# A change to a kernel

A Trainium2 kernel in Tile. Each change is traced through the code before it is run; then its result is given, and at the end why.

## The inputs

From the reference program:

~~~python
kernel_name = 'mk_adaln_ffn_d2_seqx_r8_5d5998'
~~~

The reference program's inputs, by name, type and shape:

~~~text
x: float32 [64, 32, 512]
itok_B_8_3872: int32 [64]
itok_B_2_6: int32 [64]
L0_cond_log_dt: float32 [32]
L0_cond_C: float32 [32, 64, 2]
L0_cond_log_A_real: float32 [32, 64]
L0_cond_A_imag: float32 [32, 64]
L0_cond_D: float32 [32]
L0_ffn_weight: float32 [512, 512]
L0_ffn_lora_A: float32 [8, 512, 16]
L0_ffn_lora_B: float32 [8, 16, 512]
L0_ffn_gw1: float32 [32, 512]
L0_ffn_gb1: float32 [32]
L0_ffn_ln_gamma: float32 [32]
L0_ffn_ln_beta: float32 [32]
L0_ffn_gw2: float32 [8, 32]
L0_ffn_gb2: float32 [8]
L1_cond_W_gate: float32 [1376, 512]
L1_cond_W_up: float32 [1376, 512]
L1_cond_W_down: float32 [512, 1376]
L1_cond_A_gate: float32 [1, 16, 16, 512]
L1_cond_B_gate: float32 [1, 16, 1376, 16]
L1_cond_A_up: float32 [1, 16, 16, 512]
L1_cond_B_up: float32 [1, 16, 1376, 16]
L1_cond_A_down: float32 [1, 16, 16, 1376]
L1_cond_B_down: float32 [1, 16, 512, 16]
L1_ffn_gate_w: float32 [16, 512]
L1_ffn_w_gate_up: float32 [16, 256, 512]
L1_ffn_w_down: float32 [16, 512, 128]
L1_ffn_shared_w_gate_up: float32 [1024, 512]
L1_ffn_shared_w_down: float32 [512, 512]
~~~

## The kernel

This version passes the check below. Parts that the changes do not touch are left out, as marked.

~~~python
from contextlib import ExitStack
import numpy as np
import concourse.bass as bass
import concourse.tile as tile
from concourse import mybir
from concourse._compat import with_exitstack
F32 = mybir.dt.float32
I32 = mybir.dt.int32
AF = mybir.ActivationFunctionType
ALU = mybir.AluOpType
AX = mybir.AxisListType
PSUM = bass.MemoryType.PSUM
DRAM = bass.MemoryType.DRAM
P = 128
B, H, L = 64, 32, 512
NS = 64
TB, NTB = 512, 4
HB = TB // B
NC = L // P
NT = B * H // P
E0, R0, G0 = 8, 16, 32
CAP = int(3.0 * B * H / E0)
F, NF = 1376, 11
E1 = 16
NS1 = 4
NTE = 47
NA, NB = 16, 32
NQ = NA + NB
KW = 640
SLOT = 1536
GB = 8
NG, TG = B // GB, GB * H
HG = GB // 2
RK = 16
TW = HG * RK // 2
DW = L // 2 + 2 * TW
FP = NF * P
NJ = (NF + 1) // 2
NQ_A = NC + NJ
AW = 2 * RK * NQ_A
TWO_PI_HI = 6.28125
TWO_PI_LO = 2.0 * np.pi - 6.28125
LN2_HI = 0.693145751953125
LN2_LO = np.log(2.0) - 0.693145751953125
MAGIC = 12582912.0
EDGE = 3.1415925
C_ID, C_ONE, C_POS, C_L, C_R = 0, 128, 256, 304, 308
C_SGN, C_B1, C_B2, C_IOTA = 310, 311, 315, 319
C_OWN = 335
C_HALF = 339
NCONST = 355
D_UP, D_COL, D_TOK = 0, 128, 256
NDISP = 272
def _constants():
# ... lines 55 to 70 left out
    for at, phase in ((C_B1, p < NS), (C_B2, p >= NS)):
# ... lines 72 to 82 left out
    d[:, D_TOK : D_TOK + NT] = b // HG * P + h * HG + b % HG
    return c, d
@with_exitstack
def kernel_body(ctx: ExitStack, tc: tile.TileContext, a: dict, out: bass.AP):
    nc = tc.nc
    mm, tt, ts = nc.tensor.matmul, nc.vector.tensor_tensor, nc.vector.tensor_scalar
    stt, red = nc.vector.scalar_tensor_tensor, nc.vector.tensor_reduce
    const = ctx.enter_context(tc.tile_pool(name="const", bufs=1))
    keep = ctx.enter_context(tc.tile_pool(name="keep", bufs=1, side="right"))
    dram = ctx.enter_context(tc.tile_pool(name="dram", bufs=1, space=DRAM))
    ps_mm = ctx.enter_context(tc.tile_pool(name="ps_mm", bufs=2, space=PSUM))
    ps_td = ctx.enter_context(tc.tile_pool(name="ps_td", bufs=2, space=PSUM))
    ps_acc = ctx.enter_context(tc.tile_pool(name="ps_acc", bufs=4, space=PSUM))
    def bank(pool, name):
        return pool.tile([P, TB], F32, tag="bank", name=name)
    def over(x, n):
        return x.unsqueeze(2).to_broadcast([x.shape[0], x.shape[1], n])
    def rows(x, n):
        return x.unsqueeze(1).to_broadcast([x.shape[0], n, x.shape[1]])
    cst = const.tile([P, NCONST], F32, name="cst")
    s4 = const.tile([P, 5, H], F32, name="s4")
    nc.sync.dma_start(s4, a["s4"])
    nc.sync.dma_start(cst, a["cst"])
    dsk = const.tile([1, H], F32, name="dsk")
    nc.gpsimd.dma_start(dsk, a["dskip"])
    ints = const.tile([P, 2, B], I32, name="ints")
    nc.gpsimd.dma_start(ints[:, 0, :], a["length"].partition_broadcast(P))
    nc.gpsimd.dma_start(ints[:, 1, :], a["lora_idx"].partition_broadcast(P))
    row0 = const.tile([P, 3 * G0 + E0], F32, name="row0")
    nc.gpsimd.dma_start(row0, a["row0"].partition_broadcast(P))
    gw2 = const.tile([G0, E0], F32, name="gw2")
    nc.gpsimd.dma_start(gw2, a["gw2"])
    ag = const.tile([P, NC, G0 + P], F32, name="ag")
    nc.gpsimd.dma_start(ag, a["ag"])
    gw = const.tile([P, NC, E1], F32, name="gw")
    nc.gpsimd.dma_start(gw, a["gw"])
    ident = cst[:, C_ID : C_ID + P]
    ones = cst[:, C_ONE : C_ONE + P]
    def col(i):
        return cst[:, i : i + 1]
    def top2(v, oh, best, low, pool):
        t, n = v.shape[1], v.shape[2]
        iota = rows(cst[:, C_IOTA : C_IOTA + n], t)
        at = pool.tile([P, t], F32, tag="top_at", name="top_at")
        cand = pool.tile([P, t, n], F32, tag="top_cand", name="top_cand")
        rest = pool.tile([P, t, n], F32, tag="top_rest", name="top_rest")
# ... lines 129 to 137 left out
    xall = keep.tile([P, NC, H, B], F32, name="xall")
# ... lines 139 to 143 left out
    wl0 = first.enter_context(tc.tile_pool(name="wl0", bufs=1))
    w0 = wl0.tile([P, NC + 1, L], F32, name="w0")
    nc.sync.dma_start(w0, a["w0"])
    kpad = dram.tile([H, KW], F32, name="kpad")
    with tc.tile_pool(name="kgen", bufs=1, side="right") as kg:
        def small(name, n=H):
            return kg.tile([P, n], F32, name=name)
        def exp_parts(x, n, name):
            k, r, m = small(f"k_{name}", n), small(f"r_{name}", n), small(f"m_{name}", n)
            s = kg.tile([P, n], I32, name=f"s_{name}")
# ... lines 154 to 187 left out
        th = kg.tile([P, H, NQ], F32, name="th")
        kk = kg.tile([P, H, NQ], F32, name="kk")
        dec = kg.tile([P, H, NQ], F32, name="dec")
        sn1 = kg.tile([P, H, NQ], F32, name="sn1")
        sn2 = kg.tile([P, H, NA], F32, name="sn2")
        th3, k3, sn3 = (kg.tile([P, 2, H], F32, name=x) for x in ("th3", "k3", "sn3"))
# ... lines 194 to 197 left out
        HH = H // 2
        def angles(hs):
            tt(th[:, hs, :], over(im[:, hs], NQ), rows(pos, HH), ALU.mult)
            sine(sn1[:, hs, :], th[:, hs, :], kk[:, hs, :], C_B1)
            sine(sn2[:, hs, :], th[:, hs, 0:NA], kk[:, hs, 0:NA], C_B2)
            tt(sn1[:, hs, NA:NQ], sn1[:, hs, NA:NQ], dec[:, hs, NA:NQ], ALU.mult)
# ... lines 204 to 223 left out
        tt(t0, t0, t1, ALU.add)
        nc.vector.reciprocal(rden, t0)
        ts(rden, rden, 2.0, None, ALU.mult)
        p_re, q_im = small("p_re"), small("q_im")
# ... lines 228 to 236 left out
        zero = kg.tile([H, P - 1], F32, name="zero")
        nc.vector.memset(zero, 0.0)
        nc.gpsimd.dma_start(kpad[:, 0 : P - 1], zero)
        ksb = kg.tile([P, H, NB], F32, name="ksb")
        def kernels(g):
# ... lines 242 to 246 left out
            product = tt(wk, wk, dec[:, hs, 0:NA], ALU.mult)
            kp = bank(ps_mm, f"kp_{g}")
            for i in range(HH):
                mm(kp[:NA, i * NB : (i + 1) * NB], wk[:, i, :], sn1[:, g * HH + i, NA:NQ], start=True, stop=True)
            nc.vector.tensor_copy(ksb[:NA, hs, :], kp[:NA, :].rearrange("a (h b) -> a h b", b=NB))
            done = tt(ksb[0:1, hs, 0], ksb[0:1, hs, 0], dsk[:, hs], ALU.add)
            nc.gpsimd.dma_start(
                kpad[hs, P - 1 : P - 1 + L].rearrange("h (a b) -> a h b", b=NB), ksb[:NA, hs, :]
            )
            return product, done
        product, _ = kernels(0)
        with tc.issue_after(product.ins):
            angles(slice(HH, H))
        _, done = kernels(1)
    cond = ExitStack()
    wcond = cond.enter_context(tc.tile_pool(name="wcond", bufs=1, side="right"))
    lora = cond.enter_context(tc.tile_pool(name="lora", bufs=2, side="right"))
    wc = wcond.tile([P, NF, 2 * L], F32, name="wc")
    wn = wcond.tile([P, NF, 2, DW], F32, name="wn")
    intf = const.tile([P, 2, B], F32, name="intf")
    mlen = const.tile([P, NC, B], F32, name="mlen")
    row_a, row_b = const.tile([P, B], I32, name="row_a"), const.tile([P, 2, NG], I32, name="row_b")
    own = const.tile([P, 2, NG], I32, name="own")
    rows_f = const.tile([P, B + 2 * NG], F32, name="rows_f")
    nc.gpsimd.dma_start(own, a["lora_own"])
    with tc.issue_after(done.ins):
        nc.vector.tensor_copy(intf, ints)
        for j in range(NC):
            ts(mlen[:, j, :], intf[:, 0, :], col(C_L + j), None, ALU.is_gt)
    def table_rows():
        ts(rows_f[:, 0:B], intf[:, 1, :], float(P), col(C_L), ALU.mult, ALU.add)
        nc.vector.tensor_copy(row_a, rows_f[:, 0:B])
        nc.vector.tensor_copy(rows_f[:, B:], own.rearrange("p k g -> p (k g)"))
        ts(rows_f[:, B:], rows_f[:, B:], float(RK), col(C_R), ALU.mult, ALU.add)
        nc.vector.tensor_copy(row_b.rearrange("p k g -> p (k g)"), rows_f[:, B:])
    def adapters(g):
        wa = lora.tile([P, GB, AW], F32, tag="wa", name=f"wa_{g}", bufs=1)
        for b in range(GB):
            at = bass.IndirectOffsetOnAxis(ap=row_a[:, g * GB + b : g * GB + b + 1], axis=0)
            last = nc.gpsimd.indirect_dma_start(wa[:, b, :], None, a[f"la{b // HG}"], at)
        wb = lora.tile([P, 2 * FP], F32, tag="wb", name=f"wb_{g}")
        wd = lora.tile([P, L], F32, tag="wd", name=f"wd_{g}")
        with tc.issue_after(last.ins):
            for which in range(2):
                at = bass.IndirectOffsetOnAxis(ap=row_b[:, which, g : g + 1], axis=0)
                nc.gpsimd.indirect_dma_start(wb[:, which * FP : (which + 1) * FP], None, a[f"lb{which}"], at)
            at = bass.IndirectOffsetOnAxis(ap=row_b[:, 0, g : g + 1], axis=0)
            nc.gpsimd.indirect_dma_start(wd, None, a["ld"], at)
        return wa.rearrange("p b (i q) -> p b i q", q=NQ_A), wb, wd
    x1d = dram.tile([NTB, P, NC, TB], F32, name="x1d")
    with tc.tile_pool(name="l0", bufs=1) as l0, tc.tile_pool(name="l0b", bufs=2) as l0b:
        hg = l0.tile([P, NT, G0], F32, name="hg")
        tmp = [l0.tile([P, 4, P], F32, name=f"tmp_{tb}") for tb in range(NTB)]
        for tb in range(NTB):
            yT = l0b.tile([P, NC, TB], F32, tag="yT", name=f"yT_{tb}")
            for hl in range(HB):
                h = tb * HB + hl
                if h % 2 == 0:
                    g = l0b.tile([P, 2, L], F32, tag="g", name=f"g_{h}", bufs=3)
                    load = nc.sync.dma_start(
                        g, bass.AP(tensor=kpad.tensor, offset=kpad.offset + h * KW, ap=[[1, P], [KW, 2], [1, L]])
                    )
                    if 4 <= h // 2 < 4 + NF:
                        j = h // 2 - 4
                        with tc.issue_after(load.ins):
                            nc.sync.dma_start(wc[:, j, :], a["cw"][j])
                            nc.sync.dma_start(wn[:, j, :, TW : TW + L // 2], a["cn"][j])
                y = bank(ps_mm, f"y_{h}")
                cols = slice(hl * B, (hl + 1) * B)
                for d in range(NC):
                    mm(
                        y[:, d * B : NC * B],
                        g[:, h % 2, d * P : (d + 1) * P],
# ... lines 320 to 324 left out
            if tb == 1:
                with tc.issue_after(kept.ins):
                    table_rows()
                got = [adapters(0)]
            for i in range(4):
                n = tb * 4 + i
                gt = bank(ps_td, f"gt_{n}")
                for c in range(NC):
                    mm(
                        gt[:, 0 : G0 + P],
                        yT[:, c, i * P : (i + 1) * P],
# ... lines 336 to 339 left out
                tt(hg[:, n, :], gt[:, 0:G0], row0[:, 0:G0], ALU.add)
                nc.scalar.copy(tmp[tb][:, i, :], gt[:, G0 : G0 + P])
            for o in range(NC):
                ps = bank(ps_acc, f"main_{tb}_{o}")
                for c in range(NC):
                    mm(
                        ps,
                        w0[:, c, o * P : (o + 1) * P],
# ... lines 348 to 352 left out
        mu, var, rstd, nw = (l0.tile([P, NT], F32, name=x) for x in ("mu", "var", "rstd", "nw"))
        sq = l0b.tile([P, TB], F32, tag="tw", name="sq").rearrange("p (n g) -> p n g", g=G0)
# ... lines 355 to 360 left out
        nc.scalar.activation(rstd, var, AF.Sqrt)
        nc.vector.reciprocal(rstd, rstd)
        tt(nw, rstd, rstd, ALU.mult)
        tt(nw, nw, var, ALU.mult)
# ... lines 365 to 369 left out
        ts(hg, hg, 0.0, None, ALU.max)
        gp = bank(ps_mm, "gates")
        for tb in range(NTB):
            tr = bank(ps_td, f"hgT_{tb}")
            for i in range(4):
                nc.tensor.transpose(tr[:G0, i * P : (i + 1) * P], hg[:, tb * 4 + i, :], ident)
            hT = l0b.tile([P, TB], F32, tag="tw", name=f"hT_{tb}")
            nc.vector.tensor_copy(hT[:G0], tr[:G0, :])
            for i in range(4):
                n = tb * 4 + i
                mm(gp[:, n * E0 : (n + 1) * E0], hT[:G0, i * P : (i + 1) * P], gw2, start=True, stop=True)
        gates = l0.tile([P, NT, E0], F32, name="gates_sb")
        tt(gates, gp[:, 0 : NT * E0].rearrange("p (n e) -> p n e", e=E0), rows(row0[:, 3 * G0 :], NT), ALU.add)
        oh, best = l0.tile([P, 2, NT, E0], F32, name="oh0"), l0.tile([P, 2, NT], F32, name="best0")
        top2(gates, oh, best, -1e30, l0)
        sg = l0.tile([P, 2, NT], F32, name="sg0")
        tt(sg[:, 1, :], best[:, 1, :], best[:, 0, :], ALU.subtract)
        nc.scalar.activation(sg[:, 1, :], sg[:, 1, :], AF.Exp)
        ts(sg[:, 0, :], sg[:, 1, :], 1.0, None, ALU.add)
        nc.vector.reciprocal(sg[:, 0, :], sg[:, 0, :])
        tt(sg[:, 1, :], sg[:, 1, :], sg[:, 0, :], ALU.mult)
        cn = bank(ps_mm, "counts")
        for n in range(NT):
            mm(cn[:, 0 : 2 * E0], ones, oh[:, :, n, :], start=(n == 0), stop=(n == NT - 1))
        allowed = l0.tile([P, 2, E0], F32, name="allowed")
        ts(
# ... lines 396 to 405 left out
        wgt = l0.tile([P, NT * E0], F32, name="wgt")
        tt(wgt, oh[:, 0, :, :].rearrange("p n e -> p (n e)"), oh[:, 1, :, :].rearrange("p n e -> p (n e)"), ALU.add)
        for tb in range(NTB):
            flat = tmp[tb].rearrange("p i (e r) -> p (i e) r", r=R0)
            tt(flat, flat, over(wgt[:, tb * 4 * E0 : (tb + 1) * 4 * E0], R0), ALU.mult)
            tr = bank(ps_td, f"tmpT_{tb}")
            for i in range(4):
                nc.tensor.transpose(tr[:, i * P : (i + 1) * P], tmp[tb][:, i, :], ident)
            tw = l0b.tile([P, TB], F32, tag="tw", name=f"tw_{tb}")
            nc.scalar.copy(tw, tr)
            for o in range(NC):
                ps = bank(ps_acc, f"lora_{tb}_{o}")
                mm(ps, w0[:, NC, o * P : (o + 1) * P], tw, start=True, stop=True)
                tt(xT[tb][:, o, :], xT[tb][:, o, :], ps, ALU.add)
            nc.gpsimd.dma_start(x1d[tb], xT[tb])
    first.close()
    zd = dram.tile([NT * P, L], F32, name="zd")
    yd = dram.tile([NTE * P, L], F32, name="yd")
    wshared = ctx.enter_context(tc.tile_pool(name="wshared", bufs=1))
    sw = [wshared.tile([P, SLOT], F32, name=f"sw_{j}") for j in range(NS1)]
    for j in range(NS1):
        nc.sync.dma_start(sw[j], a["sw"][j])
    glu = ctx.enter_context(tc.tile_pool(name="glu", bufs=2))
    rt = ctx.enter_context(tc.tile_pool(name="rt", bufs=1))
    disp = rt.tile([P, NDISP], F32, name="disp")
    nc.gpsimd.dma_start(disp, a["disp"])
    lg = rt.tile([P, NT, E1], F32, name="lg")
    oh = rt.tile([P, 2, NT, E1], F32, name="oh")
    best, shr = rt.tile([P, 2, NT], F32, name="best"), rt.tile([P, 2, NT], F32, name="shr")
    mx, sm = rt.tile([P, NT], F32, name="mx"), rt.tile([P, NT], F32, name="sm")
    both = rt.tile([P, NT, E1], F32, name="both")
    posi = rt.tile([P, 2, NT], I32, name="posi")
    tok = rt.tile([P, NTE + 1], I32, name="tok")
    of_tile = rt.tile([1, NTE + 1], I32, name="of_tile")
    zT = xT
    NE = NT * E1
    def logits(q):
        lp = bank(ps_td, f"lp_{q}")
        for c in range(NC):
            mine = xall[:, c, :, q * 16 : (q + 1) * 16]
            mm(lp[:E1, :], gw[:, c, :], mine, start=(c == 0), stop=(c == NC - 1))
        lt = glu.tile([P, TB], F32, tag="si", name=f"lt_{q}")[:E1, :]
        nc.scalar.copy(lt, lp[:E1, :])
        return lt
    def by_tokens(q, lt):
        lp = bank(ps_td, f"lpt_{q}")
        for n in range(NTB):
            nc.tensor.transpose(lp[:, n * E1 : (n + 1) * E1], lt[:, n * P : (n + 1) * P], ident[:E1, :E1])
        to = lg[:, q * NTB : (q + 1) * NTB, :]
        nc.vector.tensor_copy(to, lp[:, 0 : NTB * E1].rearrange("p (n e) -> p n e", e=E1))
    def chosen(q):
        ns = slice(q * NTB, (q + 1) * NTB)
# ... lines 458 to 461 left out
        red(sm[:, ns], x, AX.X, ALU.add)
        nc.vector.reciprocal(sm[:, ns], sm[:, ns])
        tt(x, x, over(sm[:, ns], E1), ALU.mult)
        top2(x, o, b, -2.0, rt)
        tt(sm[:, ns], b[:, 0, :], b[:, 1, :], ALU.add)
        nc.vector.reciprocal(sm[:, ns], sm[:, ns])
        tt(shr[:, :, ns], b, rows(sm[:, ns], 2), ALU.mult)
        tt(both[:, ns, :], o[:, 0, :, :], o[:, 1, :, :], ALU.add)
    def gate_up(ps, tb, j, which, cs=range(NC), bs=slice(0, B)):
        to = ps.rearrange("p (h b) -> p h b", b=B)[:, :, bs]
        for c in cs:
            i = which * L + c * P
            mine = xall[:, c, tb * HB : (tb + 1) * HB, bs]
            mm(to, sw[j][:, i : i + P], mine, start=(c == 0), stop=(c == NC - 1))
    by_hand = {mybir.EngineType.PE, mybir.EngineType.DVE, mybir.EngineType.Activation}
    ordered, l1s = ExitStack(), ExitStack()
    ordered.enter_context(tc.manual_schedule(engines=by_hand))
    l1 = l1s.enter_context(tc.tile_pool(name="l1c", bufs=2))
    rdm = [l1.tile([P, GB * RK], F32, name=f"rdm_{half}", bufs=1) for half in range(2)]
    for half in range(2):
        nc.vector.memset(rdm[half], 0.0)
    def columns(g, j):
        lo = j // NJ * RK
        src = got[g][0][:, :, lo : lo + RK, NC + j % NJ].rearrange("p (h s b) r -> p s h b r", h=2, s=2)
        for half in range(2):
            at = half * (TW + L // 2)
            to = wn[:, j, :, at : at + TW].rearrange("p s (b r) -> p s b r", r=RK)
            nc.vector.tensor_copy(to, src[:, :, half])
    def batches(g, c, half=None):
        lo, n = (g * GB, GB) if half is None else (g * GB + half * HG, HG)
        return xall[:, c, :, lo : lo + n]
    def gathered_down(g):
        wr = l1.tile([P, 2, NC, P], F32, tag="wr", name=f"wr_{g}", bufs=1)
        for half in range(2):
            src = got[g][0][:, half * HG : (half + 1) * HG, :, 0:NC].rearrange("p b i c -> p c b i")
            nc.scalar.copy(wr[:, half].rearrange("p c (b i) -> p c b i", b=HG), src)
        return wr
    def ranks(g, wr):
        ps = bank(ps_td, f"r_{g}")
        for half in range(2):
            for c in range(NC):
                mm(
                    ps[:, half * P : (half + 1) * P],
                    wr[:, half, c, :],
# ... lines 506 to 509 left out
        r = l1.tile([P, 2, TG], F32, tag="r", name=f"rs_{g}")
# ... lines 511 to 519 left out
    def features(half):
        return slice(TW, DW - TW) if half == 0 else slice(0, L // 2)
    class Group:
        def __init__(self, g):
            self.g = g
            self.zp = [[bank(ps_acc, f"zp_{g}_{half}_{s}") for s in range(2)] for half in range(2)]
        def down(self, j, at):
            for half in range(2):
                lo = half * TW
                for s in range(2):
                    mm(
                        self.zp[half][s][:, 0 : DW - TW],
                        at[:, half, :],
                        wn[:, j, s, lo : lo + DW - TW],
                        start=(j == 0),
                        stop=(j == NF - 1),
                    )
        def own(self):
# ... lines 538 to 547 left out
            self.zt = [l1.tile([P, L], F32, tag="zt", name=f"zt_{self.g}_{half}", bufs=3) for half in range(2)]
# ... lines 549 to 552 left out
        def turn_own(self):
            ps = bank(ps_td, f"rdt_{self.g}")
            for half in range(2):
                nc.tensor.transpose(ps[:, half * P : (half + 1) * P], rdm[half], ident)
            self.rd = l1.tile([P, 2 * P], F32, tag="rd", name=f"rd_{self.g}")
            nc.scalar.copy(self.rd, ps[:, 0 : 2 * P])
        def adapt(self):
            for half in range(2):
                zl = bank(ps_td, f"zl_{self.g}_{half}")
                mm(zl, self.rd[:, half * P : (half + 1) * P], got[self.g][2], start=True, stop=True)
                zt = self.zt[half]
                tt(zt, zt, zl, ALU.add)
                n = self.g * 2 + half
                nc.sync.dma_start(zd[n * P : (n + 1) * P, :], zt)
        def turn(self):
            for half in range(2):
                ps = bank(ps_td, f"ztp_{self.g}_{half}")
                for c in range(NC):
                    nc.tensor.transpose(ps[:, c * P : (c + 1) * P], self.zt[half][:, c * P : (c + 1) * P], ident)
                lo = self.g * GB + half * HG
                copy = (nc.vector.tensor_copy, nc.scalar.copy)[half]
                copy(xall[:, :, :, lo : lo + HG], ps.rearrange("p (c h b) -> p c h b", c=NC, b=HG))
    for j in range(NF):
        columns(0, j)
    r = ranks(0, gathered_down(0))
    past = None
    for g in range(NG):
        wa, wb, wd = got[g]
        this = Group(g)
        before = None
        for j in range(NF):
            ps = bank(ps_mm, f"gu_{g}_{j}")
            for which in range(2):
                half = ps[:, which * TG : (which + 1) * TG]
                for c in range(NC):
                    i = which * L + c * P
                    mm(half, wc[:, j, i : i + P], batches(g, c), start=(c == 0), stop=False)
                if which == 0 and j == 0 and past is not None:
                    past.turn_own()
                i = which * FP + j * P
                mm(half, wb[:, i : i + P], r[:, which, :], start=False, stop=True)
            si = glu.tile([P, TB], F32, tag="si", name=f"si_{g}_{j}")[:, 0:TG]
            nc.scalar.activation(si, ps[:, 0:TG], AF.Silu)
            at = glu.tile([P, TB], F32, tag="at", name=f"at_{g}_{j}")[:, 0:TG]
            at = at.rearrange("p (k t) -> p k t", k=2)
            tt(
                at.rearrange("p k (h b) -> p h k b", b=HG),
                si.rearrange("p (h k b) -> p h k b", k=2, b=HG),
                ps[:, TG : 2 * TG].rearrange("p (h k b) -> p h k b", k=2, b=HG),
                ALU.mult,
            )
            if past is not None:
                if j == 0:
                    past.adapt()
# ... lines 607 to 611 left out
            if j == 2 and g + 1 < NG:
                got.append(adapters(g + 1))
            if before is not None:
                this.down(j - 1, before)
            before = at
# ... lines 617 to 632 left out
        past = this
    acc, pools, wall, places = [], [], [], []
    wide = ExitStack()
    def shared(tb, behind=None, midway=None, hooks=None, first=None):
        op = []
        hooks = hooks or {}
        def done(*step):
            if step in hooks:
                hooks[step]()
        def down(j, at):
            if j == 0:
                op.extend(bank(ps_acc, f"op_{tb}_{o}") for o in range(NC))
            for o in range(NC):
                i = 2 * L + o * P
                mm(op[o], sw[j][:, i : i + P], at, start=(j == 0), stop=(j == NS1 - 1))
            done("down", j)
        before = None
        for j in range(NS1):
            if j == 0 and first is not None:
                pair = first()
            else:
                banks = ps_mm if hooks else (ps_mm, ps_td)[j % 2]
                pair = []
                for which in range(2):
                    pair.append(bank(banks, f"sgu_{tb}_{j}_{which}"))
                    gate_up(pair[-1], tb, j, which)
                    if which == 0:
                        done("gate", j)
            si = glu.tile([P, TB], F32, tag="si", name=f"ssi_{tb}_{j}")
            nc.scalar.activation(si, pair[0], AF.Silu)
            at = glu.tile([P, TB], F32, tag="at", name=f"sat_{tb}_{j}")
            product = tt(at, si, pair[1], ALU.mult)
            if j == 0:
                x1 = pools[tb // 2].tile([P, NC, TB], F32, tag="acc", name=f"x1_{tb}")
                nc.sync.dma_start(x1, x1d[tb])
                acc.append(x1)
            done("up", j)
            if behind is not None:
                with tc.issue_after(product.ins):
                    behind(j)
            if before is not None:
                down(j - 1, before)
            before = at
            if j == 1 and midway is not None:
                midway()
        down(NS1 - 1, before)
        for o in range(NC):
            tt(x1[:, o, :], x1[:, o, :], op[o], ALU.add)
    def begun():
        pair = [bank(ps_mm, f"sgu_0_0_{which}") for which in range(2)]
        there, last = slice(0, B - 16), slice(B - 16, B)
        gate_up(pair[0], 0, 0, 0, bs=there)
# ... lines 685 to 689 left out
        past.adapt()
        cond.close()
        wbig = wide.enter_context(tc.tile_pool(name="wbig", bufs=1, side="right"))
        wall.append(wbig.tile([P, E1, SLOT], F32, name="wall"))
        for e in range(E1):
            nc.sync.dma_start(wall[0][:, e, :], a["xw"][e])
        gate_up(pair[1], 0, 0, 1, range(3, NC), there)
        past.turn()
        l1s.close()
        pools.append(ctx.enter_context(tc.tile_pool(name="early", bufs=2)))
        lt = logits(NG // 2 - 1)
        gate_up(pair[0], 0, 0, 0, bs=last)
        gate_up(pair[1], 0, 0, 1, bs=last)
        by_tokens(NG // 2 - 1, lt)
        return pair
    routing = ExitStack()
    def summed(x, n, step):
        pad, s, k = n // 2 * step, 1, 0
        while s < n:
            d = s * step
            tt(x[:, 1 - k, pad:], x[:, k, pad:], x[:, k, pad - d : pad + n * step - d], ALU.add)
            s, k = 2 * s, 1 - k
        return x[:, k, pad:]
    class Places:
        def __init__(self):
            rw = routing.enter_context(tc.tile_pool(name="rtw", bufs=1))
            self.rb = routing.enter_context(tc.tile_pool(name="rtb", bufs=2))
            self.cum = rw.tile([P, 2, NE // 2 + NE], F32, name="cum")
            self.tot, self.place = rw.tile([P, NE], F32, name="tot"), rw.tile([P, NT, E1], F32, name="place")
            self.cut = rw.tile([P, 2, E1 // 2 + E1], F32, name="cut")
            self.ntl, self.base = rw.tile([P, E1], F32, name="ntl"), rw.tile([P, E1], F32, name="base")
            self.pos, self.til, self.off = (rw.tile([P, 2, NT], F32, name=x) for x in ("pos", "til", "off"))
            self.owner = rw.tile([1, NTE + 1], F32, name="owner")
            nc.vector.memset(self.cum[:, :, 0 : NE // 2], 0.0)
            nc.vector.memset(self.cut[:, :, 0 : E1 // 2], 0.0)
            self.made = []
        def counts(self):
            flat = both.rearrange("p n e -> p (n e)")
            ahead, total = bank(ps_td, "ahead"), bank(ps_td, "total")
            mm(total[:, 0:NE], ones, flat, start=True, stop=True)
            mm(ahead[:, 0:NE], disp[:, D_UP : D_UP + P], flat, start=True, stop=True)
            cum, cut, ntl, base, place = self.cum, self.cut, self.ntl, self.base, self.place
            nc.vector.tensor_copy(self.tot, total[:, 0:NE])
            nc.vector.tensor_copy(cum[:, 0, NE // 2 :], total[:, 0:NE])
            upto = summed(cum, NT, E1)
            ts(ntl, upto[:, NE - E1 :], 1.0 / P, (P - 1.0) / P - 0.5 + 0.5 / P, ALU.mult, ALU.add)
            ts(ntl, ntl, MAGIC, MAGIC, ALU.add, ALU.subtract)
            nc.vector.tensor_copy(cut[:, 0, E1 // 2 :], ntl)
            self.ends = summed(cut, E1, 1)
            tt(base, self.ends, ntl, ALU.subtract)
            ts(base, base, float(P), None, ALU.mult)
            pf = place.rearrange("p n e -> p (n e)")
            tt(pf, upto, self.tot, ALU.subtract)
            tt(pf, pf, ahead[:, 0:NE], ALU.add)
            tt(place, place, rows(base, NT), ALU.add)
        def positions(self):
            pos, til, off, place = self.pos, self.til, self.off, self.place
            for k in range(2):
                tt(oh[:, k, :, :], oh[:, k, :, :], place, ALU.mult)
                red(pos[:, k, :], oh[:, k, :, :], AX.X, ALU.add)
            nc.vector.tensor_copy(posi, pos)
            ts(til, pos, 1.0 / P, -0.5 + 0.5 / P, ALU.mult, ALU.add)
            ts(til, til, MAGIC, MAGIC, ALU.add, ALU.subtract)
            stt(off, til, -float(P), pos, ALU.mult, ALU.add)
        def owners(self):
            past = self.cum[0:1].rearrange("p k n -> p (k n)").rearrange("p (t e) -> p t e", e=E1)
            at = disp[0:1, D_COL : D_COL + NTE + 1]
            tt(past, over(at, E1), rows(self.ends[0:1, :], NTE + 1), ALU.is_ge)
            red(self.owner, past, AX.X, ALU.add)
            ts(self.owner, self.owner, E1 - 1.0, None, ALU.min)
            nc.vector.tensor_copy(of_tile, self.owner)
        def one_hot(self, i):
            k, ns = i % 2, slice(i // 2 * 4, i // 2 * 4 + 4)
            at_row = self.rb.tile([P, 4, P], F32, tag="at_row", name=f"at_row_{i}")
            at = disp[:, D_COL : D_COL + P]
            tt(at_row, rows(at, 4), over(self.off[:, k, ns], P), ALU.is_equal)
            in_tile = self.rb.tile([P, 4, NTE + 1], F32, tag="in_tile", name=f"in_tile_{i}")
            tt(in_tile, rows(at[:, 0 : NTE + 1], 4), over(self.til[:, k, ns], NTE + 1), ALU.is_equal)
            ids = disp[:, D_TOK + i // 2 * 4 : D_TOK + i // 2 * 4 + 4]
            tt(in_tile, in_tile, over(ids, NTE + 1), ALU.mult)
            self.made.append((at_row, in_tile))
        def listed(self, i):
            if i == 0:
                self.held = bank(ps_td, "held")
            for n in range(4):
                at_row, in_tile = self.made[i]
                mm(
                    self.held[:, 0 : NTE + 1],
                    at_row[:, n, :],
                    in_tile[:, n, :],
                    start=(i == 0 and n == 0),
                    stop=(i == NQ_L - 1 and n == 3),
                )
            if i == NQ_L - 1:
                nc.vector.tensor_copy(tok, self.held[:, 0 : NTE + 1])
    NQ_L = 2 * NT // 4
    def begin_places():
        chosen(NG // 2 - 1)
        places.append(Places())
    def listing(i):
        def both_engines():
            if i < NQ_L:
                places[0].one_hot(i)
            if i > 0:
                places[0].listed(i - 1)
        return both_engines
    hooks = {
        ("up", 0): begin_places,
        ("down", 0): lambda: places[0].counts(),
        ("up", 2): lambda: (places[0].positions(), places[0].owners()),
        ("up", 3): listing(0),
    }
    shared(0, hooks=hooks, first=begun)
    steps = [("gate", 0), ("up", 0), ("gate", 1), ("up", 1), ("down", 0), ("gate", 2), ("up", 2), ("down", 1)]
    shared(1, hooks={s: listing(i + 1) for i, s in enumerate(steps)})
    routing.close()
    ordered.close()
    wflat = wall[0].rearrange("p e s -> p (e s)")
    with tc.tile_pool(name="ex", bufs=2) as ex:
        def gathered(t):
            zr = ex.tile([P, L], F32, tag="zr", name=f"zr_{t}", bufs=3)
            nc.gpsimd.indirect_dma_start(
                zr, None, zd[:, :], bass.IndirectOffsetOnAxis(ap=tok[:, t : t + 1], axis=0)
            )
            return zr
        def turned(t, zr):
            ps = bank(ps_td, f"zrp_{t}")
            for c in range(NC):
                nc.tensor.transpose(ps[:, c * P : (c + 1) * P], zr[:, c * P : (c + 1) * P], ident)
            x = ex.tile([P, NC, P], F32, tag="zx", name=f"zx_{t}")
            nc.scalar.copy(x.rearrange("p c t -> p (c t)"), ps)
            return x
        def gated(t, x):
            start = nc.tensor.snap(nc.tensor.value_load(of_tile[0:1, t : t + 1], min_val=0, max_val=E1 - 1) * SLOT)
            ps = bank(ps_mm, f"egu_{t}")
            for c in range(NC):
                mm(ps[:, 0:256], x[:, c, :], wflat[:, bass.ds(start + c * 256, 256)], start=(c == 0), stop=(c == NC - 1))
            si = ex.tile([P, P], F32, tag="esi", name=f"esi_{t}")
            nc.scalar.activation(si, ps[:, 0:P], AF.Silu)
            at = ex.tile([P, P], F32, tag="eat", name=f"eat_{t}")
            tt(at, si, ps[:, P : 2 * P], ALU.mult)
            return start, at
        def flipped(t, at):
            ps = bank(ps_acc, f"eap_{t}")
            nc.tensor.transpose(ps[:, 0:P], at, ident)
            x = ex.tile([P, P], F32, tag="eax", name=f"eax_{t}")
            nc.vector.tensor_copy(x, ps[:, 0:P])
            return x
        def lowered(t, start, x):
            ps = bank(ps_acc, f"ey_{t}")
            mm(ps, x, wflat[:, bass.ds(start + 1024, L)], start=True, stop=True)
            y = ex.tile([P, L], F32, tag="ey", name=f"eys_{t}")
            nc.vector.tensor_copy(y, ps)
            nc.sync.dma_start(yd[t * P : (t + 1) * P, :], y)
        x = turned(0, gathered(0))
        late = None
        for t in range(NTE):
            start, at = gated(t, x)
            if t + 1 < NTE:
                x = turned(t + 1, gathered(t + 1))
            if late is not None:
                lowered(*late)
            late = (t, start, flipped(t, at))
        lowered(*late)
    wide.close()
    pools.append(ctx.enter_context(tc.tile_pool(name="late_acc", bufs=2, side="right")))
    with tc.tile_pool(name="fin", bufs=NT) as fin:
        order = [q * NTB + tb for tb in range(NTB) for q in range(NTB)]
        pairs = []
        for n in order:
            g = [fin.tile([P, L], F32, tag=f"g{k}", name=f"g{k}_{n}", bufs=(NT, 4)[k]) for k in range(2)]
            for k in range(2):
                nc.gpsimd.indirect_dma_start(
                    g[k], None, yd[:, :], bass.IndirectOffsetOnAxis(ap=posi[:, k, n : n + 1], axis=0)
                )
            pairs.append(g)
        def weighed(lo, hi):
            for i in range(lo, hi):
                n, g = order[i], pairs[i]
                ts(g[0], g[0], shr[:, 0, n : n + 1], None, ALU.mult)
                stt(g[0], g[1], shr[:, 1, n : n + 1], g[0], ALU.mult, ALU.add)
        cuts = (0, 0, 4, 7, 10, 13, NT)
        shared(2, behind=lambda j: weighed(cuts[j], cuts[j + 1]))
        def routed():
            for tb in range(NTB):
                for o in range(NC):
                    ps = bank((ps_mm, ps_td)[o % 2], f"moe_{tb}_{o}")
                    by_head = ps.rearrange("p (h b) -> p h b", b=B)
                    for q in range(4):
                        src = pairs[tb * 4 + q][0][:, o * P : (o + 1) * P]
                        nc.tensor.transpose(by_head[:, :, q * 2 * GB : (q + 1) * 2 * GB], src, ident)
                    tt(acc[tb][:, o, :], acc[tb][:, o, :], ps, ALU.add)
                    if tb < NTB - 1:
                        nc.sync.dma_start(out[tb, :, o, :], acc[tb][:, o, :])
        shared(3, behind=lambda j: weighed(cuts[4 + j], cuts[5 + j]) if j < 2 else None, midway=routed)
        for o in range(NC):
            nc.sync.dma_start(out[3, :, o, :], acc[3][:, o, :])
def _layout(v):
    n = {k: np.asarray(x) for k, x in v.items()}
    def chunks(w, reverse=False):
        w = w.reshape(NC, P, -1)
        return (w[:, ::-1] if reverse else w).transpose(1, 0, 2)
    def reversed_cols(w):
        return w.reshape(w.shape[0], -1, P)[:, :, ::-1].reshape(w.shape)
    a = dict(zip(("cst", "disp"), _constants(), strict=True))
    x = n["x"].reshape(B, NTB, HB, NC, P)[..., ::-1]
    a["xT"] = x.transpose(1, 4, 3, 2, 0).reshape(NTB, P, NC, TB)
# ... lines 897 to 912 left out
    def padded(w):
        return np.concatenate([w, np.zeros((NF * P - F, w.shape[1]), w.dtype)]).reshape(NF, P, -1)
    cw = []
    for name in ("W_gate", "W_up"):
        w = padded(n[f"L1_cond_{name}"]).reshape(NF, P, NC, P)[..., ::-1]
        cw.append(w.transpose(0, 3, 2, 1).reshape(NF, P, L))
    a["cw"] = np.concatenate(cw, 2)
    a["cn"] = padded(n["L1_cond_W_down"].T).reshape(NF, P, 2, L // 2)
    def by_row(w, nk):
        return w.reshape(E1, RK, nk, P).transpose(0, 3, 1, 2)
    la = [by_row(n[f"L1_cond_{x}"][0].reshape(E1, RK, NC, P)[..., ::-1], NC) for x in ("A_gate", "A_up")]
    wide = ((0, 0), (0, 0), (0, FP - F))
    dn = by_row(np.pad(n["L1_cond_A_down"][0], wide), NF)
    dn = np.concatenate([dn, np.zeros_like(dn[..., :1])], 3)
    for half in range(2):
        t = [np.concatenate([la[half ^ k], dn[..., k * NJ : (k + 1) * NJ]], 3) for k in range(2)]
        a[f"la{half}"] = np.concatenate(t, 2).reshape(E1 * P, AW)
    for which, x in enumerate(("B_gate", "B_up")):
        a[f"lb{which}"] = np.pad(n[f"L1_cond_{x}"][0].transpose(0, 2, 1), wide).reshape(E1 * RK, FP)
    a["ld"] = n["L1_cond_B_down"][0].transpose(0, 2, 1).reshape(E1 * RK, L)
    def whole(gu, dn):
        return gu.reshape(2, P, NC, P), reversed_cols(dn.T)
    sgu = n["L1_ffn_shared_w_gate_up"].reshape(2, NC, P, L)
    sdn = n["L1_ffn_shared_w_down"]
    sw = []
    for s in range(NS1):
        gu, dn = whole(sgu[:, s], sdn[:, s * P : (s + 1) * P])
        sw.append(np.concatenate([gu.transpose(3, 0, 2, 1).reshape(P, 2 * L), dn], 1))
# ... lines 941 to 948 left out
def kernel(**inputs):
# ... lines 950 to 953 left out
    for name, x in _layout(inputs).items():
        arrays[f"in_{name}"] = x
        aps[name] = nc.dram_tensor(f"in_{name}", x.shape, mybir.dt.from_np(x.dtype), kind="ExternalInput").ap()
    out = nc.dram_tensor("out", (NTB, P, NC, TB), F32, kind="ExternalOutput").ap()
# ... lines 958 to 963 left out
~~~

## The check

Each version is built for the chip and then run in the instruction-level simulator with its race detector on. The run must end, and the outputs must be finite and agree with the reference within bounds. A version can fail by a data race, a semaphore race, a deadlock, NaN or inf, wrong values, a read of memory that it has not written, or a refusal by the build. The simulator fills memory that was never written with NaN and refuses most reads of bytes that still belong to an earlier tile. Tile gives a tile its slot at its first write; tiles of one tag take their slots in the order in which the code first writes them, while other ready work may be reordered; a deadlock over slots is found when the kernel is built. The race detector takes semaphore waits and drains, with what follows from them, as order. Queue order serves between TensorE's matmuls and transposes, except in the row-tile case below; on another engine it does not order a compute instruction's write after an earlier compute instruction's read, whatever the distance. It also counts as data races, when nothing orders them, two engines on one PSUM bank and 32-partition quadrant, reads included; two matmuls from different row tiles of one tiling mode into one bank and quadrant; and two Pool instructions in which different Q7 cores both read or both write the same 16 partitions, the cores being counted from each operand's start partition. A wait on an engine's compute instruction covers its earlier compute instructions. Most reads of SBUF or PSUM bytes last written under another tensor's name are refused, padding included.

## Change 1, to the kernel above

~~~diff
--- before.py
+++ after.py
@@ -24,6 +24,7 @@
 E1 = 16
 NS1 = 4
 NTE = 47
+NTU = 42
 NA, NB = 16, 32
 NQ = NA + NB
 KW = 640
@@ -294,8 +295,13 @@
             nc.gpsimd.indirect_dma_start(wd, None, a["ld"], at)
         return wa.rearrange("p b (i q) -> p b i q", q=NQ_A), wb, wd
     x1d = dram.tile([NTB, P, NC, TB], F32, name="x1d")
+    yd = dram.tile([NTE * P, L], F32, name="yd")
     with tc.tile_pool(name="l0", bufs=1) as l0, tc.tile_pool(name="l0b", bufs=2) as l0b:
         hg = l0.tile([P, NT, G0], F32, name="hg")
+        none = l0.tile([P, L], F32, name="none")
+        nc.gpsimd.memset(none, 0.0)
+        for t in range(NTU, NTE):
+            nc.gpsimd.dma_start(yd[t * P : (t + 1) * P, :], none)
         tmp = [l0.tile([P, 4, P], F32, name=f"tmp_{tb}") for tb in range(NTB)]
         for tb in range(NTB):
             yT = l0b.tile([P, NC, TB], F32, tag="yT", name=f"yT_{tb}")
@@ -420,7 +426,6 @@
             nc.gpsimd.dma_start(x1d[tb], xT[tb])
     first.close()
     zd = dram.tile([NT * P, L], F32, name="zd")
-    yd = dram.tile([NTE * P, L], F32, name="yd")
     wshared = ctx.enter_context(tc.tile_pool(name="wshared", bufs=1))
     sw = [wshared.tile([P, SLOT], F32, name=f"sw_{j}") for j in range(NS1)]
     for j in range(NS1):
@@ -658,6 +663,7 @@
                     gate_up(pair[-1], tb, j, which)
                     if which == 0:
                         done("gate", j)
+            done("products", j)
             si = glu.tile([P, TB], F32, tag="si", name=f"ssi_{tb}_{j}")
             nc.scalar.activation(si, pair[0], AF.Silu)
             at = glu.tile([P, TB], F32, tag="at", name=f"sat_{tb}_{j}")
@@ -758,6 +764,7 @@
             red(self.owner, past, AX.X, ALU.add)
             ts(self.owner, self.owner, E1 - 1.0, None, ALU.min)
             nc.vector.tensor_copy(of_tile, self.owner)
+            nc.vector.tensor_copy(of_tile[:, NTE : NTE + 1], self.ends[0:1, E1 - 1 : E1])
         def one_hot(self, i):
             k, ns = i % 2, slice(i // 2 * 4, i // 2 * 4 + 4)
             at_row = self.rb.tile([P, 4, P], F32, tag="at_row", name=f"at_row_{i}")
@@ -793,6 +800,62 @@
             if i > 0:
                 places[0].listed(i - 1)
         return both_engines
+    def gathered(t):
+        zr = pool_of[0].tile([P, L], F32, tag="zr", name=f"zr_{t}", bufs=3)
+        nc.gpsimd.indirect_dma_start(
+            zr, None, zd[:, :], bass.IndirectOffsetOnAxis(ap=tok[:, t : t + 1], axis=0)
+        )
+        return zr
+    def turned(t, zr):
+        ps = bank(ps_td, f"zrp_{t}")
+        for c in range(NC):
+            nc.tensor.transpose(ps[:, c * P : (c + 1) * P], zr[:, c * P : (c + 1) * P], ident)
+        x = pool_of[0].tile([P, NC, P], F32, tag="zx" if mm_of[0] is ps_mm else "zr", name=f"zx_{t}", bufs=2 if mm_of[0] is ps_mm else 3)
+        nc.scalar.copy(x.rearrange("p c t -> p (c t)"), ps)
+        return x
+    def gated(t, x):
+        start = nc.tensor.snap(nc.tensor.value_load(of_tile[0:1, t : t + 1], min_val=0, max_val=E1 - 1) * SLOT)
+        ps = bank(mm_of[0], f"egu_{t}")
+        for c in range(NC):
+            mm(ps[:, 0:256], x[:, c, :], wall[0].rearrange("p e s -> p (e s)")[:, bass.ds(start + c * 256, 256)], start=(c == 0), stop=(c == NC - 1))
+        si = pool_of[0].tile([P, P], F32, tag="esi", name=f"esi_{t}")
+        nc.scalar.activation(si, ps[:, 0:P], AF.Silu)
+        at = pool_of[0].tile([P, P], F32, tag="eat", name=f"eat_{t}")
+        tt(at, si, ps[:, P : 2 * P], ALU.mult)
+        return start, at
+    def flipped(t, at):
+        ps = bank(acc_of[0], f"eap_{t}")
+        nc.tensor.transpose(ps[:, 0:P], at, ident)
+        x = pool_of[0].tile([P, P], F32, tag="eax", name=f"eax_{t}")
+        nc.vector.tensor_copy(x, ps[:, 0:P])
+        return x
+    def lowered(t, start, x):
+        ps = bank(acc_of[0], f"ey_{t}")
+        mm(ps, x, wall[0].rearrange("p e s -> p (e s)")[:, bass.ds(start + 1024, L)], start=True, stop=True)
+        y = pool_of[0].tile([P, L], F32, tag="ey", name=f"eys_{t}")
+        nc.vector.tensor_copy(y, ps)
+        nc.sync.dma_start(yd[t * P : (t + 1) * P, :], y)
+    def worked(lo, hi, x=None):
+        x = turned(lo, gathered(lo)) if x is None else x
+        late = None
+        for t in range(lo, hi):
+            start, at = gated(t, x)
+            if t + 1 < hi:
+                x = turned(t + 1, gathered(t + 1))
+            if late is not None:
+                lowered(*late)
+            late = (t, start, flipped(t, at))
+        lowered(*late)
+    experts, pool_of, ahead, acc_of, mm_of = ExitStack(), [], [], [ps_acc], [ps_mm]
+    def more():
+        routing.close()
+        pool_of.append(experts.enter_context(tc.tile_pool(name="ex", bufs=2)))
+        ahead.append(turned(0, gathered(0)))
+        used = nc.values_load(of_tile[0:1, NTE : NTE + 1], min_val=0, max_val=NTE)
+        acc_of[0] = mm_of[0] = ps_td
+        with tc.If(used > NTU):
+            worked(NTU, NTE)
+        acc_of[0], mm_of[0] = ps_acc, ps_mm
     hooks = {
         ("up", 0): begin_places,
         ("down", 0): lambda: places[0].counts(),
@@ -801,56 +864,10 @@
     }
     shared(0, hooks=hooks, first=begun)
     steps = [("gate", 0), ("up", 0), ("gate", 1), ("up", 1), ("down", 0), ("gate", 2), ("up", 2), ("down", 1)]
-    shared(1, hooks={s: listing(i + 1) for i, s in enumerate(steps)})
-    routing.close()
+    shared(1, hooks={("products", NS1 - 1): more} | {s: listing(i + 1) for i, s in enumerate(steps)})
     ordered.close()
-    wflat = wall[0].rearrange("p e s -> p (e s)")
-    with tc.tile_pool(name="ex", bufs=2) as ex:
-        def gathered(t):
-            zr = ex.tile([P, L], F32, tag="zr", name=f"zr_{t}", bufs=3)
-            nc.gpsimd.indirect_dma_start(
-                zr, None, zd[:, :], bass.IndirectOffsetOnAxis(ap=tok[:, t : t + 1], axis=0)
-            )
-            return zr
-        def turned(t, zr):
-            ps = bank(ps_td, f"zrp_{t}")
-            for c in range(NC):
-                nc.tensor.transpose(ps[:, c * P : (c + 1) * P], zr[:, c * P : (c + 1) * P], ident)
-            x = ex.tile([P, NC, P], F32, tag="zx", name=f"zx_{t}")
-            nc.scalar.copy(x.rearrange("p c t -> p (c t)"), ps)
-            return x
-        def gated(t, x):
-            start = nc.tensor.snap(nc.tensor.value_load(of_tile[0:1, t : t + 1], min_val=0, max_val=E1 - 1) * SLOT)
-            ps = bank(ps_mm, f"egu_{t}")
-            for c in range(NC):
-                mm(ps[:, 0:256], x[:, c, :], wflat[:, bass.ds(start + c * 256, 256)], start=(c == 0), stop=(c == NC - 1))
-            si = ex.tile([P, P], F32, tag="esi", name=f"esi_{t}")
-            nc.scalar.activation(si, ps[:, 0:P], AF.Silu)
-            at = ex.tile([P, P], F32, tag="eat", name=f"eat_{t}")
-            tt(at, si, ps[:, P : 2 * P], ALU.mult)
-            return start, at
-        def flipped(t, at):
-            ps = bank(ps_acc, f"eap_{t}")
-            nc.tensor.transpose(ps[:, 0:P], at, ident)
-            x = ex.tile([P, P], F32, tag="eax", name=f"eax_{t}")
-            nc.vector.tensor_copy(x, ps[:, 0:P])
-            return x
-        def lowered(t, start, x):
-            ps = bank(ps_acc, f"ey_{t}")
-            mm(ps, x, wflat[:, bass.ds(start + 1024, L)], start=True, stop=True)
-            y = ex.tile([P, L], F32, tag="ey", name=f"eys_{t}")
-            nc.vector.tensor_copy(y, ps)
-            nc.sync.dma_start(yd[t * P : (t + 1) * P, :], y)
-        x = turned(0, gathered(0))
-        late = None
-        for t in range(NTE):
-            start, at = gated(t, x)
-            if t + 1 < NTE:
-                x = turned(t + 1, gathered(t + 1))
-            if late is not None:
-                lowered(*late)
-            late = (t, start, flipped(t, at))
-        lowered(*late)
+    worked(0, NTU, ahead[0])
+    experts.close()
     wide.close()
     pools.append(ctx.enter_context(tc.tile_pool(name="late_acc", bufs=2, side="right")))
     with tc.tile_pool(name="fin", bufs=NT) as fin:
~~~

### Trace

1. Hunks in order.
 - `NTU = 42` is a new constant.
 - `yd` moves up beside `x1d`; `none` is a new [128, 512] fp32 tile in `l0` (2048 bytes). It gets a Pool memset and five Pool-queue DMAs into rows 42*128 to 47*128 of `yd`.
 - The old `yd` line is removed.
 - `shared` gains the hook point `done("products", j)` before the Silu.
 - `owners` adds a one-element copy into `of_tile[:, 47:48]`.
 - The expert helpers move out, with pools chosen through `pool_of`, `mm_of` and `acc_of`. `more()` closes `routing`, opens `ex`, turns tile 0, loads `used`, and runs tiles 42 to 46 under `tc.If(used > NTU)` with `ps_td`.
 - `shared(1)` gets the extra hook; tiles 0 to 41 run afterwards, then `experts.close()`.

2. Space with `none`, in bytes per partition.
 - `const`: 1440+640+128+512+416+32+2560+256+512+1024+256+64+64+320 = 8224.
 - `xall` is 32768 and `w0` is 5*512*4 = 10240.
 - `wc` is 11*1024*4 = 45056. `wn` is 11*2*320*4 = 28160.
 - `lora`: `wa` 8*320*4 = 10240, `wb` 2*11264, `wd` 2*2048, together 36864.
 - `l0b`: `yT` 16384, `g` 12288, `tw` 4096, together 32768.
 - `l0` printed: `hg` 2048, `tmp` 8192, four statistics 256, `gates` 512, `oh0` 1024, `best0` 128, top2 tiles 64+512+512, `sg0` 128, `allowed` 64, `wgt` 512, together 13952.
 - The sum is 208032, and 210080 with `none`. The usable space is about 208 KiB, so about 2,700 remain. Lines 139-143, 355-360 and 396-405 are not shown and could hold further tiles. `xT` has the shape of slices of `xall`, and the later code reads `xall` where `zT = xT`, so a second 32 KiB copy would not fit the passing code either. The printed lines give no overflow, but the margin is thin.

3. Who writes `none` before its DMAs? `nc.gpsimd.memset(none, 0.0)` covers all 128 partitions and all 512 columns. The five DMAs depend on it through the tile. Pool writes SBUF, which is legal, and the DMAs have equal shapes and dtypes. This closes on the memset.

4. Does the zero fill fight the later writes to `yd`? The writes `yd[t * P : (t + 1) * P, :]` for t = 42..46 inside the If overlap the zeros. Both go through the same DRAM tile, so a tracked write-after-write exists and Tile emits the wait. Tiles 0..41 touch other rows. The final gathers read `yd[:, :]` as a whole: rows 0..41 come from `worked(0, NTU, ahead[0])`, rows 42..46 from zeros or from the If. No unwritten row remains.

5. Could a token need a skipped tile? `ends` is the inclusive sum of `ntl` over 16 experts, so element 15 is the number of tiles in use, at most 32+15 = 47. With used <= 42, every position is below 42*128. With used = 43..47 the branch computes all five. `max_val=NTE` admits 47. Values are correct on both sides.

6. Is `self.ends` still intact at the new copy? `owners` takes its scratch from `self.cum`, while `ends` lies in `self.cut`. The new copy follows the copy of `self.owner` into all 48 entries, both on VectorE and on the same tile, so the write-after-write is tracked. Entry 47 was never used as an expert number, since t stops at 46. Casting a one-element fp32 integer to int32 is the same kind of copy as its neighbour.

7. Is `routing` closed too early? `steps` has eight entries, giving listing(1) to listing(8). The last is ("down", 1), reached in the j = 2 trip of `shared(1)` because `down(j - 1, before)` runs there. It calls `listed(7)`, which copies `held` to `tok`. The hook ("products", 3) comes in the j = 3 trip. All uses of `rtw` and `rtb` precede `routing.close()`. Pool nesting is also sound: `early` was opened before `rtw`, and `ex` opens after `rtw` and `rtb` are closed.

8. Space for `ex`: 3*2048 + 2*2048 + 3*2*512 + 2*2048 = 17408. It stood beside `early`, `wshared`, `glu`, `rt` and `wall` before as well, so nothing grows. The `zx` request inside the If uses tag `zr`; NC*P = L = 512, so slot sizes agree.

9. PSUM at `more()`. `sgu_1_3_0` and `sgu_1_3_1` hold both `ps_mm` slots, since `banks = ps_mm if hooks`, and their readers come after the hook. `op_1_0..3` hold all four `ps_acc` slots. Would the branch ask for either? `acc_of[0] = mm_of[0] = ps_td` precedes `worked(NTU, NTE)`, so every bank there is from `ps_td`. `held` was released by the copy to `tok`. Before the switch, `turned(0, ...)` also takes `ps_td`.

10. `ps_td` order in the branch: zrp_42, egu_42, zrp_43, eap_42, egu_43, zrp_44, ey_42, eap_43, and so on to ey_46. With two slots, zrp_43 takes the slot of zrp_42, whose ScalarE copy came earlier in code. eap_42 takes that of egu_42, read by the earlier Silu and `tt`. egu_43 waits for the zrp_43 copy, earlier on ScalarE. ey_42 waits for egu_43 or zrp_44, all of whose readers precede it. By-hand program order on PE, DVE and ACT therefore forms no cycle.

11. SBUF slots: zr_0, zr_42 and zx_42 fill three. zr_43 takes zr_0's slot, freed by the transposes of tile 0. zx_43 takes zr_42's, freed by transposes. zr_44 takes zx_42's, last read by the matmuls of `gated(42)`. Meanwhile zx_0 sits in one `zx` slot untouched, and no `zx` slot is asked for in the If. `eax` with two slots keeps `late` alive until `lowered`. The last trip t = 46 skips the gather and ends with `lowered(*late)`. No slot cycle.

12. Reads after the branch: `ahead[0]` is written outside the If, so a skipped branch leaves it valid. `mm_of` and `acc_of` return to `ps_mm` and `ps_acc` before `worked(0, NTU, ...)`. No tile written only inside the branch is read outside it except `yd`, covered by step 4. The open `op_1_*` groups sit in other banks, so the `start=True` matmuls in `ps_td` cannot clear their bits.

13. Waits across the If: Tile generates all semaphores and treats an If as one discrete unit. Slots released inside it (`zr`, `esi`, `eat`, `eax`, `ey`, `ps_td`) are reused by the tiles written after the If. Whether a conditional unit is accepted inside `manual_schedule` is builder behaviour that the printed lines do not decide.

14. Names: `worked` reads `pool_of`, `mm_of`, `acc_of` at call time, after they are bound. `ahead` inside `Places.counts` is local. `wall[0]` exists since `begun` ran in `shared(0)`. The DMAs of `wall` and the writes of `zd` by the last `adapt` both precede the hook and are tracked. The dictionary union has distinct keys.

15. Weighing: nothing printed gives a race, a slot cycle, an unwritten read or a wrong value. The riskiest new access is the gather from `yd` rows whose computed writes may be skipped; the zero fill together with `used > NTU` closes it. The remaining risks are the If within a by-hand schedule and roughly 2.7 KB of room in the `l0` phase. A pass is expected.

Verdict before the run: it passes the check (chance of passing: 70 in 100).

### Result

The version passed the check. It also gave the right result on a Trainium2 chip.

## Why change 1 passed

A near version deadlocked:

~~~text
DeadlockException: Deadlock detected!
Tile zx_42_4087 (needed by I-4077, BassTileConditionalBlock from kernel.py::856) is waiting for a slot of tag 'zx' of pool 'ex' (bufs=2); only 1 of that tag's slots is held (by zx_0_4061), but this control-flow block can't start until as many are free as its body uses.
If the tiles on a line above must be live at the same time, raise bufs= for their tag or give some of them another tag.
  line 975, in kernel: with tile.TileContext(nc) as tc:
~~~

From that version to this one:

~~~diff
--- before.py
+++ after.py
@@ -811,10 +811,10 @@
         for c in range(NC):
             nc.tensor.transpose(ps[:, c * P : (c + 1) * P], zr[:, c * P : (c + 1) * P], ident)
-        x = pool_of[0].tile([P, NC, P], F32, tag="zx", name=f"zx_{t}")
+        x = pool_of[0].tile([P, NC, P], F32, tag="zx" if mm_of[0] is ps_mm else "zr", name=f"zx_{t}", bufs=2 if mm_of[0] is ps_mm else 3)
         nc.scalar.copy(x.rearrange("p c t -> p (c t)"), ps)
         return x
     def gated(t, x):
         start = nc.tensor.snap(nc.tensor.value_load(of_tile[0:1, t : t + 1], min_val=0, max_val=E1 - 1) * SLOT)
-        ps = bank(ps_mm, f"egu_{t}")
+        ps = bank(mm_of[0], f"egu_{t}")
         for c in range(NC):
             mm(ps[:, 0:256], x[:, c, :], wall[0].rearrange("p e s -> p (e s)")[:, bass.ds(start + c * 256, 256)], start=(c == 0), stop=(c == NC - 1))
@@ -847,5 +847,5 @@
             late = (t, start, flipped(t, at))
         lowered(*late)
-    experts, pool_of, ahead, acc_of = ExitStack(), [], [], [ps_acc]
+    experts, pool_of, ahead, acc_of, mm_of = ExitStack(), [], [], [ps_acc], [ps_mm]
     def more():
         routing.close()
@@ -853,8 +853,8 @@
         ahead.append(turned(0, gathered(0)))
         used = nc.values_load(of_tile[0:1, NTE : NTE + 1], min_val=0, max_val=NTE)
-        acc_of[0] = ps_td
+        acc_of[0] = mm_of[0] = ps_td
         with tc.If(used > NTU):
             worked(NTU, NTE)
-        acc_of[0] = ps_acc
+        acc_of[0], mm_of[0] = ps_acc, ps_mm
     hooks = {
         ("up", 0): begin_places,
~~~

The place most likely to break is the slot demand of `with tc.If(used > NTU):`. The message states the rule: the block "can't start until as many are free as its body uses". Sequential reuse inside the body therefore does not excuse a slot held outside it.

At the block, `ahead[0]` (zx_0) holds one of the two `zx` slots until `worked(0, NTU, ahead[0])`, which comes after it. The near version's body also used tag `zx`, needed two slots, and deadlocked on zx_42. The passing line `tag="zx" if mm_of[0] is ps_mm else "zr"` moves the body's turned tiles to `zr`. All three `zr` slots can be free, because zr_0's only readers are tile 0's transposes, issued before the block.

PSUM follows the same pattern. sgu_1_3_0 and sgu_1_3_1 hold both `ps_mm` slots across the hook, and op_1_0 to op_1_3 hold all four of `ps_acc`. `acc_of[0] = mm_of[0] = ps_td` keeps the body in the two `ps_td` slots, which held and zrp_0 have given up. In the near version `bank(ps_mm, f"egu_{t}")` likely fails by the same rule; its message names only `zx`, and that fault alone was not run.

Rows 42 to 46 of `yd` are defined either way, by the zero fill or by the branch.

The trace in hindsight. Steps 9 and 11 decided it: the body asks for no `ps_mm`, `ps_acc` or `zx` slot. The up-front slot count was not seen, so the `zr` argument is only half made.

Step 11, "zr_0, zr_42 and zx_42 fill three", is false: zr_0 must be gone before the block starts, and the first three are zr_42, zx_42 and zr_43.

Step 2's `const` entry "1440" stands: 355 * 4 = 1420, and an SBUF tile is padded to a multiple of 32 bytes per partition, which gives 1440. The sums 8224, 208032 and 210080 hold, leaving about 2,700 of about 212,800.

Step 2 also rests on left-out lines (xT as slices of `xall`, further tiles). The result settles that space, and step 13's doubt about an If inside `manual_schedule`.

To carry over. When a conditional block is placed among live tiles in Tile, count for each pool tag the slots its whole body uses, and check that this many are free, or already held by tiles that the body itself uses, before the block starts, with other tiles held across it still counted as held.
